# A change to a kernel

A Trainium2 kernel in Tile for eight cores. Each change is traced through the code before it is run; then its result is given, and at the end why.

## The inputs

From the reference program:

~~~python
kernel_name = 'mk_recurrent_d1_jaxref_r4_5c5fb3'
~~~

The reference program's inputs, by name, type and shape, before any split over the cores:

~~~text
L0_attn_x: bfloat16 [32, 512, 256]
L0_attn_x_proj_w: bfloat16 [64, 256]
L0_attn_dt_proj_w: bfloat16 [256, 32]
L0_attn_dt_proj_b: bfloat16 [256]
L0_attn_A_log: bfloat16 [256, 16]
L0_attn_D: bfloat16 [256]
L0_attn_x_proj_b_w: bfloat16 [64, 256]
L0_attn_dt_proj_b_w: bfloat16 [256, 32]
L0_attn_dt_proj_b_b: bfloat16 [256]
L0_attn_A_b_log: bfloat16 [256, 16]
L0_attn_D_b: bfloat16 [256]
L0_ffn_Wp1: bfloat16 [256, 128]
L0_ffn_bp1: bfloat16 [128]
L0_ffn_Wp2: bfloat16 [128, 8]
L0_ffn_bp2: bfloat16 [8]
L0_ffn_W1: bfloat16 [8, 256, 512]
L0_ffn_b1: bfloat16 [8, 512]
L0_ffn_W2: bfloat16 [8, 512, 256]
L0_ffn_b2: bfloat16 [8, 256]
L0_ffn_Wo: bfloat16 [256, 256]
L0_ffn_bo: bfloat16 [256]
~~~

## The kernel

This version passes the check below.

~~~python
import concourse.bass as bass
import concourse.tile as tile
from concourse import mybir
from concourse.kernels.custom_comms.mesh import tile_mesh_allgather_device
F32 = mybir.dt.float32
BF = mybir.dt.bfloat16
ACTF = mybir.ActivationFunctionType
ALU = mybir.AluOpType
ET = mybir.EngineType
NB, L, DI, NS, R = 4, 512, 256, 16, 32
P = "L0_attn_"
Q = "L0_ffn_"
LA = 12
CBN = 4
def input_shard_spec():
    return {"L0_attn_x": (("core_a", "core_b", "hbm"), None, None)}
def is_b(b, k, s):
    if b == 0 and k == 0 and s < 8:
        return False
    if b == 3 and k == 1 and s >= NS - 3:
        return False
    return s % 2 == 1
def kernel(tc, ins, outs):
    nc = tc.nc
    x_in, out = ins[P + "x"], outs[0]
    V, S, G, T, SY = nc.vector, nc.scalar, nc.gpsimd, nc.tensor, nc.sync
    from contextlib import ExitStack
    with ExitStack() as st:
        cst = st.enter_context(tc.sbuf_pool(name="cst", bufs=1))
        wk = st.enter_context(tc.sbuf_pool(name="wk", bufs=2))
        hp = st.enter_context(tc.sbuf_pool(name="hp", bufs=5))
        dgp = st.enter_context(tc.sbuf_pool(name="dgp", bufs=4))
        drp = st.enter_context(tc.tile_pool(name="drp", bufs=1, space=bass.MemoryType.DRAM))
        bxp = st.enter_context(tc.psum_pool(name="bxp", bufs=2))
        yp = st.enter_context(tc.psum_pool(name="yp", bufs=1))
        mp = st.enter_context(tc.psum_pool(name="mp", bufs=2))
        st.enter_context(tc.manual_schedule(engines={ET.PE, ET.Activation, ET.DVE, ET.Pool}))
        def ps(shape, dt=F32):
            return mp.tile(shape, dt, name="m", tag="m")
        xs = [cst.tile([128, 4, DI], BF, name="x%d" % b) for b in range(NB)]
        def ldx(b):
            SY.dma_start(out=xs[b][:], in_=x_in[b, :, :].rearrange("(j p) d -> p j d", p=128))
        xl = cst.tile([4, DI], BF, name="xl")
        pw = cst.tile([64, 2, DI], BF, name="pw")
        dtw = cst.tile([128, 2, 2, R], BF, name="dtw")
        al = cst.tile([128, 2, 2, NS], BF, name="al")
        dsm = cst.tile([128, 2, 2, 2], BF, name="dsm")
        wp1 = cst.tile([128, 2, 128], BF, name="wp1")
        wp2 = cst.tile([128, 8], BF, name="wp2")
        bp1 = cst.tile([128, 1], BF, name="bp1")
        bp2 = cst.tile([1, 8], BF, name="bp2")
        wo = cst.tile([128, 2, DI], BF, name="wo")
        bo = cst.tile([1, DI], BF, name="bo")
        ldx(0)
        S.dma_start(out=xl[:], in_=x_in[:, L - 1, :])
        names = (("dt_proj_w", "A_log", "D", "dt_proj_b"), ("dt_proj_b_w", "A_b_log", "D_b", "dt_proj_b_b"))
        S.dma_start(out=pw[:, 0, :], in_=ins[P + "x_proj_w"][:, :])
        SY.dma_start(out=dtw[:, :, 0, :], in_=ins[P + names[0][0]][:, :].rearrange("(h p) r -> p h r", p=128))
        S.dma_start(out=pw[:, 1, :], in_=ins[P + "x_proj_b_w"][:, :])
        SY.dma_start(out=dtw[:, :, 1, :], in_=ins[P + names[1][0]][:, :].rearrange("(h p) r -> p h r", p=128))
        S.dma_start(out=wp1[:], in_=ins[Q + "Wp1"][:, :].rearrange("(h p) d -> p h d", p=128))
        for k, (a, b_, c, d_) in enumerate(names):
            SY.dma_start(out=dsm[:, 1, k, :], in_=ins[P + d_][:].rearrange("(h p) -> p h", p=128))
        SY.dma_start(out=bp1[:], in_=ins[Q + "bp1"][:].unsqueeze(1))
        for k, (a, b_, c, d_) in enumerate(names):
            SY.dma_start(out=al[:, :, k, :], in_=ins[P + b_][:, :].rearrange("(h p) r -> p h r", p=128))
        SY.dma_start(out=wp2[:], in_=ins[Q + "Wp2"][:, :])
        SY.dma_start(out=bp2[:], in_=ins[Q + "bp2"][:].unsqueeze(0))
        for k, (a, b_, c, d_) in enumerate(names):
            SY.dma_start(out=dsm[:, 0, k, :], in_=ins[P + c][:].rearrange("(h p) -> p h", p=128))
        for b in range(1, NB):
            ldx(b)
        SY.dma_start(out=wo[:], in_=ins[Q + "Wo"][:, :].rearrange("(h p) d -> p h d", p=128))
        SY.dma_start(out=bo[:], in_=ins[Q + "bo"][:].unsqueeze(0))
        ones = cst.tile([128, 128], BF, name="ones")
        ident = cst.tile([128, 128], BF, name="ident")
        identf = cst.tile([128, 128], F32, name="identf")
        mhalf = cst.tile([128, 4], F32, name="mhalf")
        mvx = cst.tile([128, NB + 1, 4, 2], F32, name="mvx")
        rsx = cst.tile([128, NB + 1, 4], F32, name="rsx")
        pre = cst.tile([128, 1], F32, name="pre")
        V.memset(ones[:], 1.0)
        V.memset(mhalf[:], -0.5)
        V.memset(mvx[:], 1.0)
        S.activation(pre[:], mhalf[:, 0:1], ACTF.Gelu)
        G.affine_select(out=ident[:], in_=ones[:], pattern=[[1, 128]], compare_op=ALU.is_equal, fill=0.0, base=0, channel_multiplier=-1)
        G.tensor_copy(identf[:], ident[:])
        at = [cst.tile([128, 1025], BF, name="a%d" % i) for i in range(LA)]
        for t in at:
            G.memset(t[:, 0:1025:512], 0.0)
        def stats(b, js):
            bs = [wk.tile([128, 6], F32, name="bs", bufs=6) for _ in js]
            for q, j in zip(bs, js):
                V.bn_stats(q[:], xs[b][:, j, :])
            for q, j in zip(bs, js):
                V.bn_aggr(mvx[:, b, j, :], q[:])
        def rstd(b, n=4):
            v = wk.tile([128, 4], F32, name="ve")
            V.tensor_scalar(v[:, 0:n], mvx[:, b, 0:n, 1], 1e-5, None, ALU.add)
            G.tensor_tensor(rsx[:, b, 0:n], v[:, 0:n], mhalf[:, 0:n], ALU.pow)
        xn = {}
        def norm(b, j):
            if j == 0:
                xn[b] = wk.tile([128, 4, DI], BF, name="xn", tag="t2", bufs=3)
            V.tensor_scalar(xn[b][:, j, :], xs[b][:, j, :], mvx[:, b, j, 0:1], rsx[:, b, j:j + 1], ALU.subtract, ALU.mult)
        xnT = [cst.tile([128, 2, 512], BF, name="xnT%d" % b) for b in range(NB)]
        def tpose_pe(b):
            m = ps([128, 2, 4, 128], BF)
            for j in range(4):
                for h in range(2):
                    T.transpose(m[:, h, j, :], xn[b][:, j, h * 128:h * 128 + 128], ident[:])
            return m[:].rearrange("p h j t -> p h (j t)")
        Wd = [[cst.tile([128, 2, DI], BF, name="Wd%d%d" % (k, q)) for q in range(2)] for k in range(2)]
        pbT = cst.tile([128, 2, 64], BF, name="pbT")
        BC = [cst.tile([128, 4, 64], BF, name="BC%d" % b) for b in range(NB)]
        de = [[cst.tile([128, 2, 512], F32, name="de%d%d" % (b, k)) for k in range(2)] for b in range(NB)]
        uT = [[cst.tile([128, 4, DI], BF, name="uT%d%d" % (b, k)) for k in range(2)] for b in range(NB)]
        CTd = [drp.tile([32, 512], BF, name="CTd%d" % b) for b in range(NB)]
        dsf = cst.tile([128, 2, 2, 2], F32, name="dsf")
        gt = [cst.tile([128, 4, DI], BF, name="gt%d" % b) for b in range(NB)]
        def bc_pe(b):
            m = ps([128, 4, 64])
            for j in range(4):
                for h in range(2):
                    T.matmul(m[:, j, :], xnT[b][:, h, j * 128:j * 128 + 128], pbT[:, h, :], start=(h == 0), stop=(h == 1))
            return m
        def sp_pe(b, k, h):
            m = ps([128, 512])
            for q in range(2):
                for hi in range(2):
                    T.matmul(m[:], Wd[k][q][:, hi, h * 128:h * 128 + 128], xnT[b][:, hi, :], start=(q == 0 and hi == 0), stop=(q == 1 and hi == 1))
            return m
        def sp_act(m, b, k, h):
            S.activation(de[b][k][:, h, :], m[:], ACTF.Softplus, bias=dsf[:, 1, k, h:h + 1])
        def utr_pe(u):
            m = ps([128, 2, 4, 128], BF)
            for h in range(2):
                for j in range(4):
                    T.transpose(m[:, h, j, :], u[:, h, j * 128:j * 128 + 128], ident[:])
            return m
        def ut_out(b, k):
            return uT[b][k][:].rearrange("p j (h d) -> p h j d", h=2)
        def ct_pe(b):
            m = ps([32, 512])
            for h in range(2):
                T.matmul(m[:], pbT[:, h, 32:64], xnT[b][:, h, :], start=(h == 0), stop=(h == 1))
            return m
        def ct_act(m, b):
            ct = wk.tile([32, 512], BF, name="ct")
            S.activation(ct[:], m[:], ACTF.Copy)
            SY.dma_start(out=CTd[b][:], in_=ct[:])
        LR = NB
        bsl = wk.tile([128, 6], F32, name="bs", bufs=6)
        V.bn_stats(bsl[:4], xl[:])
        V.bn_aggr(mvx[:4, LR, 0, :], bsl[:4])
        rstd(LR, 1)
        stats(0, range(4))
        rstd(0)
        xln = cst.tile([4, DI], F32, name="xln")
        V.tensor_scalar(xln[:], xl[:], mvx[:4, LR, 0, 0:1], rsx[:4, LR, 0:1], ALU.subtract, ALU.mult)
        for q in range(10):
            m = ps([128, 128])
            for j in range(4):
                T.matmul(m[:], ones[:], ones[:], start=(j == 0), stop=(j == 3))
        m = ps([128, 2, 2, 32], BF)
        for h in range(2):
            for k in range(2):
                T.transpose(m[:, h, k, :], pw[32:64, k, h * 128:h * 128 + 128], ident[32:64, 32:64], tile_position=(32, 0))
        S.activation(pbT[:].rearrange("p h (q k s) -> p h k q s", q=2, k=2)[:, 0], m[:, 0].rearrange("p k (q s) -> p k q s", q=2), ACTF.Copy)
        S.activation(pbT[:].rearrange("p h (q k s) -> p h k q s", q=2, k=2)[:, 1], m[:, 1].rearrange("p k (q s) -> p k q s", q=2), ACTF.Copy)
        m = ps([32, 2, 2, 128], BF)
        for k in range(2):
            for h in range(2):
                T.transpose(m[:, k, h, :], dtw[:, h, k, :], ident[:])
        dtwT = cst.tile([32, 2, DI], BF, name="dtwT")
        S.activation(dtwT[:].rearrange("p k (h d) -> p k h d", h=2), m[:], ACTF.Copy)
        mw = []
        for k in range(2):
            m = ps([128, 2, DI])
            for hi in range(2):
                T.matmul(m[:, hi, :], pw[0:32, k, hi * 128:hi * 128 + 128], dtwT[:, k, :], start=True, stop=True)
            S.activation(Wd[k][0][:], m[:], ACTF.Copy)
            mw.append(m)
        G.tensor_copy(dsf[:, 1], dsm[:, 1])
        wp1f = cst.tile([128, 2, 128], F32, name="wp1f")
        G.tensor_copy(wp1f[:], wp1[:])
        bp1f = cst.tile([128, 1], F32, name="bp1f")
        G.tensor_copy(bp1f[:], bp1[:])
        V.tensor_tensor(Wd[0][1][:], mw[0][:], Wd[0][0][:], ALU.subtract)
        for j in range(4):
            norm(0, j)
        mt = tpose_pe(0)
        S.activation(xnT[0][:, 0, :], mt[:, 0, :], ACTF.Copy)
        V.tensor_copy(xnT[0][:, 1, :], mt[:, 1, :])
        V.tensor_tensor(Wd[1][1][:], mw[1][:], Wd[1][0][:], ALU.subtract)
        m = ps([128, 2, 4])
        for h in range(2):
            T.transpose(m[:, h, :], xln[:, h * 128:h * 128 + 128], identf[:4, :4])
        xlT = cst.tile([128, 2, 4], F32, name="xlT")
        V.tensor_copy(xlT[:], m[:])
        m = ps([128, 4])
        for h in range(2):
            T.matmul(m[:], wp1f[:, h, :], xlT[:, h, :], start=(h == 0), stop=(h == 1))
        gl = cst.tile([128, 4], F32, name="gl")
        S.activation(gl[:], m[:], ACTF.Gelu, bias=bp1f[:, 0:1])
        u = wk.tile([128, 2, 512], BF, name="u", tag="t2", bufs=3)
        sp_act(sp_pe(0, 0, 0), 0, 0, 0)
        V.tensor_tensor(u[:, 0], de[0][0][:, 0, :], xnT[0][:, 0, :], ALU.mult)
        sp_act(sp_pe(0, 0, 1), 0, 0, 1)
        V.tensor_tensor(u[:, 1], de[0][0][:, 1, :], xnT[0][:, 1, :], ALU.mult)
        mb = bc_pe(0)
        V.tensor_copy(BC[0][:], mb[:])
        mu = utr_pe(u)
        for h in range(2):
            V.tensor_copy(ut_out(0, 0)[:, h], mu[:, h])
        sp_act(sp_pe(0, 1, 0), 0, 1, 0)
        sp_act(sp_pe(0, 1, 1), 0, 1, 1)
        aneg = cst.tile([128, 2, 2, NS], F32, name="aneg")
        S.activation(aneg[:], al[:], ACTF.Exp)
        V.tensor_scalar(aneg[:], aneg[:], -1.0, None, ALU.mult)
        rt = {"W": {}}
        def consts():
            wp2f = cst.tile([128, 8], F32, name="wp2f")
            V.tensor_copy(wp2f[:], wp2[:])
            bp2f = cst.tile([1, 8], F32, name="bp2f")
            V.tensor_copy(bp2f[:], bp2[:])
            m = ps([1, 4, 8])
            for b in range(NB):
                T.matmul(m[:, b, :], gl[:, b:b + 1], wp2f[:], start=True, stop=True)
            V.tensor_copy(dsf[:, 0], dsm[:, 0])
            dsum = cst.tile([128, 2], F32, name="dsum")
            V.tensor_tensor(dsum[:], dsf[:, 0, 0, :], dsf[:, 0, 1, :], ALU.add)
            diagd = cst.tile([128, 2, 128], BF, name="diagd")
            for h in range(2):
                V.tensor_scalar(diagd[:, h, :], ident[:], dsum[:, h:h + 1], None, ALU.mult)
            rt["diagd"] = diagd
            yield
            lg = cst.tile([1, 4, 8], F32, name="lg")
            V.tensor_tensor(lg[:], m[:], bp2f[:].unsqueeze(1).to_broadcast([1, 4, 8]), ALU.add)
            mx = cst.tile([1, 4, 8], F32, name="mx")
            ix = cst.tile([1, 4, 8], mybir.dt.uint32, name="ix")
            for b in range(NB):
                V.max_with_indices(mx[:, b, :], ix[:, b, :], lg[:, b, :])
            rt["ix"] = ix
            bos = cst.tile([1, DI], BF, name="bos")
            V.tensor_scalar(bos[:], bo[:], 0.3, None, ALU.mult)
            rt["bos"] = bos
            yield
        def wload(b):
            e = nc.sync.value_load(rt["ix"][0:1, b, 0:1], min_val=0, max_val=7)
            w1 = wk.tile([128, 2, 512], BF, name="w1", bufs=3)
            w2 = wk.tile([128, 4, DI], BF, name="w2", bufs=3)
            b1 = cst.tile([128, 4], BF, name="b1_%d" % b)
            b2 = cst.tile([128, 2], BF, name="b2_%d" % b)
            SY.dma_start(out=w1[:], in_=ins[Q + "W1"][bass.ds(e, 1), :, :].rearrange("e (h p) f -> p (e h) f", p=128))
            SY.dma_start(out=w2[:], in_=ins[Q + "W2"][bass.ds(e, 1), :, :].rearrange("e (h p) f -> p (e h) f", p=128))
            SY.dma_start(out=b1[:], in_=ins[Q + "b1"][bass.ds(e, 1), :].rearrange("e (h p) -> p (e h)", p=128))
            SY.dma_start(out=b2[:], in_=ins[Q + "b2"][bass.ds(e, 1), :].rearrange("e (h p) -> p (e h)", p=128))
            b1f = cst.tile([128, 4], F32, name="b1f_%d" % b)
            b2f = cst.tile([128, 2], F32, name="b2f_%d" % b)
            rt["W"][b] = (w1, w2, b1f, b2f, b1, b2)
        hold = [False]
        state_done = set()
        def pipe(items):
            prev = None
            for pe, post in items:
                if prev:
                    prev[1](prev[0])
                prev = (pe(), post)
                yield
            prev[1](prev[0])
        def ut_items(b, k):
            u = wk.tile([128, 2, 512], BF, name="u", tag="t2", bufs=3)
            G.tensor_tensor(u[:], de[b][k][:], xnT[b][:], ALU.mult)
            return (lambda: utr_pe(u), lambda m: S.activation(ut_out(b, k), m[:], ACTF.Copy))
        def late_u(b, k):
            it = ut_items(b, k)
            yield
            yield
            yield from pipe([it])
        def background():
            yield from consts()
            u01 = ut_items(0, 1)
            for b in range(3):
                wload(b)
            yield from pipe([(lambda: ct_pe(0), lambda m: ct_act(m, 0))])
            yield
            yield from pipe([u01])
            for b in range(1, NB):
                stats(b, (0, 1))
                yield
                stats(b, (2, 3))
                yield
                rstd(b)
                yield
                if b > 1:
                    yield from tpc(b - 1)
                norm(b, 0)
                norm(b, 1)
                yield
                norm(b, 2)
                norm(b, 3)
                yield
            yield from tpc(NB - 1)
            hold[0] = True
            its = []
            for b in range(1, NB):
                for k in range(2):
                    for h in range(2):
                        its.append((lambda b=b, k=k, h=h: sp_pe(b, k, h), lambda m, b=b, k=k, h=h: sp_act(m, b, k, h)))
            yield from pipe(its)
            hold[0] = False
            state_done.add("de")
            yield
            yield from late_u(1, 0)
            for b in range(NB):
                yield from ffn(b)
                if b < NB - 1:
                    yield from late_u(b + 1, 1)
                if b < NB - 2:
                    yield from late_u(b + 2, 0)
        def tpc(b):
            def post(m):
                S.activation(xnT[b][:], m, ACTF.Copy)
            def bcpost(m):
                S.activation(BC[b][:], m[:], ACTF.Copy)
            yield from pipe([(lambda: tpose_pe(b), post)])
            yield from pipe([(lambda: bc_pe(b), bcpost), (lambda: ct_pe(b), lambda m: ct_act(m, b))])
        def ffn(b):
            if b == 1:
                wload(3)
            w1, w2, b1f, b2f, b1, b2 = rt["W"][b]
            G.tensor_copy(b1f[:], b1[:])
            G.tensor_scalar(b2f[:], b2[:], 0.3, 1.0, ALU.mult, ALU.mult)
            yield
            h1 = wk.tile([128, 4, 512], BF, name="h1", bufs=1)
            rr = wk.tile([128, 2, 512], BF, name="rr")
            def up(f):
                m = ps([128, 512])
                for h in range(2):
                    T.matmul(m[:], w1[:, h, f * 128:f * 128 + 128], xnT[b][:, h, :], start=(h == 0), stop=(h == 1))
                return m
            def down(q):
                m = ps([128, 512])
                for f in range(4):
                    T.matmul(m[:], w2[:, f, q * 128:q * 128 + 128], h1[:, f, :], start=(f == 0), stop=(f == 3))
                return m
            def gate_pe(i):
                m = ps([128, 2, DI])
                for jj in range(2):
                    j = i * 2 + jj
                    for q in range(2):
                        T.matmul(m[:, jj, :], rr[:, q, j * 128:j * 128 + 128], wo[:, q, :], start=(jj == 0 and q == 0), stop=False)
                    T.matmul(m[:, jj, :], ones[0:1, :], rt["bos"][:], start=False, stop=False)
                    for h in range(2):
                        T.matmul(m[:, jj, h * 128:h * 128 + 128], xnT[b][:, h, j * 128:j * 128 + 128], ident[:], start=False, stop=(jj == 1 and h == 1))
                return m
            tz = {}
            def gate_act(m, i):
                mm = m[:].rearrange("p a d -> p (a d)")
                th = wk.tile([128, 512], BF, name="th", tag="t1", bufs=6)
                zb = wk.tile([128, 512], BF, name="zb", tag="t1", bufs=6)
                S.activation(th[:], mm, ACTF.Tanh, scale=0.5)
                S.activation(zb[:], mm, ACTF.Copy)
                tz[i] = (th, zb)
            def gate_pool(i):
                th, zb = tz[i]
                go = gt[b][:, i * 2:i * 2 + 2, :].rearrange("p a d -> p (a d)")
                G.tensor_tensor(th[:], th[:], zb[:], ALU.mult)
                G.tensor_tensor(go, th[:], zb[:], ALU.add)
            hold[0] = True
            yield from pipe([(lambda f=f: up(f), lambda m, f=f: S.activation(h1[:, f, :], m[:], ACTF.Gelu, bias=b1f[:, f:f + 1])) for f in range(4)])
            hold[0] = False
            yield
            yield from pipe([(lambda q=q: down(q), lambda m, q=q: S.activation(rr[:, q, :], m[:], ACTF.Identity, scale=0.3, bias=b2f[:, q:q + 1])) for q in range(2)])
            yield
            yield from pipe([(lambda i=i: gate_pe(i), lambda m, i=i: gate_act(m, i)) for i in range(2)])
            yield
            gate_pool(0)
            yield
            yield
            gate_pool(1)
            yield
            state_done.add(b)
        units = [(b, k, s) for b in range(NB) for k in range(2) for s in range(NS)]
        n = len(units)
        bx_t, h_t, hT_t, pr_t, dgB, dgC, cbt, ys = {}, {}, {}, {}, {}, {}, {}, {}
        ep = [0]
        def exp():
            i = ep[0]
            b, k, s = units[i]
            o = 0 if k else 1
            for h in range(2):
                S.activation(at[i % LA][:, h * 512 + 1:h * 512 + 512], de[b][k][:, h, o:o + 511], ACTF.Exp, scale=aneg[:, h, k, s:s + 1])
            ep[0] += 1
        def pump(i, most):
            c = 0
            while ep[0] < n and ep[0] <= i + 1:
                exp()
                c += 1
            if hold[0]:
                return
            while ep[0] < n and ep[0] < i + LA and c < most and (ep[0] < 32 or "de" in state_done):
                exp()
                c += 1
        def diag(b, c, nm):
            d = dgp.tile([128, 4, 128], BF, name=nm)
            G.affine_select(out=d[:], in_=BC[b][:, :, c:c + 1].to_broadcast([128, 4, 128]), pattern=[[0, 4], [1, 128]], compare_op=ALU.is_equal, fill=0.0, base=0, channel_multiplier=-1)
            return d
        def mkB(i):
            if i < n:
                b, k, s = units[i]
                dgB[i] = diag(b, k * 16 + s, "dgB")
        def mkC(i):
            if i < n and not is_b(*units[i]):
                b, k, s = units[i]
                dgC[i] = diag(b, 32 + k * 16 + s, "dgC")
        def loadC(i):
            if i >= n or not is_b(*units[i]):
                return
            b, k, s = units[i]
            q = s // (2 * CBN)
            if (b, k, q) not in cbt:
                t = dgp.tile([128, CBN, 512], BF, name="cb", bufs=2)
                r0 = k * 16 + q * 2 * CBN
                src = CTd[b][r0 + 1:r0 + 2 * CBN:2, :]
                SY.dma_start(out=t[:], in_=src.unsqueeze(0).to_broadcast([128, CBN, 512]))
                cbt[b, k, q] = t
        def bx(i):
            if i >= n:
                return
            b, k, s = units[i]
            m = bxp.tile([128, 2, 512], F32, name="bx")
            bx_t[i] = m
            for h in range(2):
                for j in range(4):
                    T.matmul(m[:, h, j * 128:j * 128 + 128], uT[b][k][:, j, h * 128:h * 128 + 128], dgB[i][:, j, :], start=True, stop=True)
        def scan(i):
            b, k, s = units[i]
            h_t[i] = hp.tile([128, 1024], BF, name="h")
            x = bx_t[i][:].rearrange("p h t -> p (h t)")
            if k:
                V.tensor_tensor_scan(h_t[i][:][:, ::-1], at[i % LA][:, 1:1025][:, ::-1], x[:, ::-1], 0.0, ALU.mult, ALU.add)
            else:
                V.tensor_tensor_scan(h_t[i][:], at[i % LA][:, 0:1024], x, 0.0, ALU.mult, ALU.add)
        def tr(i):
            if is_b(*units[i]):
                return
            hT_t[i] = ps([128, 8, 128], BF)
            for j in range(8):
                T.transpose(hT_t[i][:, j, :], h_t[i][:, j * 128:j * 128 + 128], ident[:])
        def post(i):
            b, k, s = units[i]
            if is_b(b, k, s):
                p = hp.tile([128, 2, 512], BF, name="pr", bufs=3)
                c = cbt[b, k, s // (2 * CBN)][:, (s % (2 * CBN)) // 2, :]
                G.tensor_tensor(p[:], h_t[i][:].rearrange("p (h t) -> p h t", h=2), c.unsqueeze(1).to_broadcast([128, 2, 512]), ALU.mult)
                pr_t[i] = p
            else:
                t = hp.tile([128, 2, 4, 128], BF, name="hT", bufs=3)
                S.activation(t[:].rearrange("p h j d -> p (h j) d"), hT_t[i][:], ACTF.Copy)
                hT_t[i] = t
        def yinit(b):
            for q in range(2):
                ys[b, q] = yp.tile([128, 2, DI], F32, name="y%d" % q)
                for jj in range(2):
                    for h in range(2):
                        t0 = (q * 2 + jj) * 128
                        T.matmul(ys[b, q][:, jj, h * 128:h * 128 + 128], xnT[b][:, h, t0:t0 + 128], rt["diagd"][:, h, :], start=(jj == 0 and h == 0), stop=False)
        left = {b: n // NB for b in range(NB)}
        def cm(i):
            b, k, s = units[i]
            if left[b] == n // NB:
                yinit(b)
            left[b] -= 1
            for j in range(4):
                y = ys[b, j // 2][:, j % 2, :]
                stop = (left[b] == 0 and j % 2 == 1)
                if is_b(b, k, s):
                    for h in range(2):
                        T.matmul(y[:, h * 128:h * 128 + 128], pr_t[i][:, h, j * 128:j * 128 + 128], ident[:], start=False, stop=stop and h == 1)
                else:
                    T.matmul(y.rearrange("p (h d) -> p h d", h=2), dgC[i][:, j, :], hT_t[i][:, :, j, :], start=False, stop=stop)
        def final(b, q, eng):
            tmp = wk.tile([128, 512], F32, name="tmp")
            V.scalar_tensor_tensor(tmp[:], ys[b, q][:].rearrange("p a d -> p (a d)"), 0.5, gt[b][:, q * 2:q * 2 + 2, :].rearrange("p a d -> p (a d)"), ALU.mult, ALU.mult)
            og = wk.tile([128, 512], BF, name="og", tag="t1", bufs=6)
            eng.tensor_tensor(og[:], tmp[:], xs[b][:, q * 2:q * 2 + 2, :].rearrange("p a d -> p (a d)"), ALU.add)
            return og
        def gather(b, q, og):
            ev = wk.tile([128, 8, 512], BF, name="ev")
            tile_mesh_allgather_device(tc, ev[:], og[:], "R p f -> S p R f", replica_groups=[list(range(8))])
            for hf in range(2):
                SY.dma_start(out=out[:, :, :].rearrange("(r q) (j p) d -> q j p r d", q=4, p=128)[b, q * 2 + hf], in_=ev[:, :, hf * 256:hf * 256 + 256])
        exp()
        exp()
        for i in range(4):
            mkB(i)
        mkC(0)
        bx(0)
        bx(1)
        bg = background()
        post_ops = {}
        fin = {}
        pend = []
        for i in range(n):
            for f in post_ops.pop(i, []):
                f()
            mkB(i + 4)
            mkC(i + 1)
            loadC(i + 5)
            next(bg, None)
            if is_b(*units[i]) or 0 not in state_done:
                next(bg, None)
            pump(i, 2)
            scan(i)
            tr(i)
            bx(i + 2)
            pend.append((i + (3 if is_b(*units[i]) else 2), i))
            for e in [e for e in pend if e[0] <= i]:
                cm(e[1])
                pend.remove(e)
            post(i)
            b = units[i][0]
            if i % 32 == 31 and b < NB - 1:
                for q in range(2):
                    post_ops.setdefault(i + 4, []).append(lambda b=b, q=q: fin.__setitem__((b, q), final(b, q, G)))
                    post_ops.setdefault(i + 7 + 4 * q, []).append(lambda b=b, q=q: gather(b, q, fin[b, q]))
        for e in pend:
            cm(e[1])
        for _ in bg:
            raise AssertionError("background work left")
        b = NB - 1
        for q in range(2):
            gather(b, q, final(b, q, V))
~~~

## The check

Each version is built for the chip and then run in the instruction-level simulator with its race detector on. The run must end, and the outputs must be finite and agree with the reference within bounds. A version can fail by a data race, a semaphore race, a deadlock, NaN or inf, wrong values, a read of memory that it has not written, or a refusal by the build. The simulator fills memory that was never written with NaN and refuses most reads of bytes that still belong to an earlier tile. Tile gives a tile its slot at its first write; tiles of one tag take their slots in the order in which the code first writes them, while other ready work may be reordered; a deadlock over slots is found when the kernel is built.

## Change 1, to the kernel above

~~~diff
--- before.py
+++ after.py
@@ -11,15 +11,14 @@
 P = "L0_attn_"
 Q = "L0_ffn_"
 LA = 12
-CBN = 4
 def input_shard_spec():
     return {"L0_attn_x": (("core_a", "core_b", "hbm"), None, None)}
 def is_b(b, k, s):
-    if b == 0 and k == 0 and s < 8:
+    if b == 0 and k == 0 and s < 6:
         return False
-    if b == 3 and k == 1 and s >= NS - 3:
+    if b == NB - 1 and k == 1 and s >= NS - 3:
         return False
-    return s % 2 == 1
+    return s % 3 != 0
 def kernel(tc, ins, outs):
     nc = tc.nc
     x_in, out = ins[P + "x"], outs[0]
@@ -59,11 +58,11 @@
         S.dma_start(out=pw[:, 1, :], in_=ins[P + "x_proj_b_w"][:, :])
         SY.dma_start(out=dtw[:, :, 1, :], in_=ins[P + names[1][0]][:, :].rearrange("(h p) r -> p h r", p=128))
         S.dma_start(out=wp1[:], in_=ins[Q + "Wp1"][:, :].rearrange("(h p) d -> p h d", p=128))
-        for k, (a, b_, c, d_) in enumerate(names):
-            SY.dma_start(out=dsm[:, 1, k, :], in_=ins[P + d_][:].rearrange("(h p) -> p h", p=128))
         SY.dma_start(out=bp1[:], in_=ins[Q + "bp1"][:].unsqueeze(1))
         for k, (a, b_, c, d_) in enumerate(names):
             SY.dma_start(out=al[:, :, k, :], in_=ins[P + b_][:, :].rearrange("(h p) r -> p h r", p=128))
+        for k, (a, b_, c, d_) in enumerate(names):
+            SY.dma_start(out=dsm[:, 1, k, :], in_=ins[P + d_][:].rearrange("(h p) -> p h", p=128))
         SY.dma_start(out=wp2[:], in_=ins[Q + "Wp2"][:, :])
         SY.dma_start(out=bp2[:], in_=ins[Q + "bp2"][:].unsqueeze(0))
         for k, (a, b_, c, d_) in enumerate(names):
@@ -72,6 +71,12 @@
             ldx(b)
         SY.dma_start(out=wo[:], in_=ins[Q + "Wo"][:, :].rearrange("(h p) d -> p h d", p=128))
         SY.dma_start(out=bo[:], in_=ins[Q + "bo"][:].unsqueeze(0))
+        zt = wk.tile([128, 4, 512], BF, name="h1", bufs=1)
+        G.memset(zt[:], 0.0)
+        img = [drp.tile([16, 65536], BF, name="img%d" % k) for k in range(2)]
+        for k in (1, 0):
+            for q in range(4):
+                SY.dma_start(out=img[k][q * 4:q * 4 + 4, :].rearrange("c (p f) -> p c f", p=128), in_=zt[:])
         ones = cst.tile([128, 128], BF, name="ones")
         ident = cst.tile([128, 128], BF, name="ident")
         identf = cst.tile([128, 128], F32, name="identf")
@@ -82,7 +87,7 @@
         V.memset(ones[:], 1.0)
         V.memset(mhalf[:], -0.5)
         V.memset(mvx[:], 1.0)
-        S.activation(pre[:], mhalf[:, 0:1], ACTF.Gelu)
+        S.activation(pre[:], mhalf[:, 0:1], ACTF.Exp)
         G.affine_select(out=ident[:], in_=ones[:], pattern=[[1, 128]], compare_op=ALU.is_equal, fill=0.0, base=0, channel_multiplier=-1)
         G.tensor_copy(identf[:], ident[:])
         at = [cst.tile([128, 1025], BF, name="a%d" % i) for i in range(LA)]
@@ -149,6 +154,10 @@
             ct = wk.tile([32, 512], BF, name="ct")
             S.activation(ct[:], m[:], ACTF.Copy)
             SY.dma_start(out=CTd[b][:], in_=ct[:])
+        def warm(n):
+            m = ps([128, 128])
+            for j in range(n):
+                T.matmul(m[:], ones[:], ones[:], start=(j == 0), stop=(j == n - 1))
         LR = NB
         bsl = wk.tile([128, 6], F32, name="bs", bufs=6)
         V.bn_stats(bsl[:4], xl[:])
@@ -158,22 +167,23 @@
         rstd(0)
         xln = cst.tile([4, DI], F32, name="xln")
         V.tensor_scalar(xln[:], xl[:], mvx[:4, LR, 0, 0:1], rsx[:4, LR, 0:1], ALU.subtract, ALU.mult)
-        for q in range(10):
-            m = ps([128, 128])
-            for j in range(4):
-                T.matmul(m[:], ones[:], ones[:], start=(j == 0), stop=(j == 3))
+        warm(30)
         m = ps([128, 2, 2, 32], BF)
         for h in range(2):
             for k in range(2):
                 T.transpose(m[:, h, k, :], pw[32:64, k, h * 128:h * 128 + 128], ident[32:64, 32:64], tile_position=(32, 0))
-        S.activation(pbT[:].rearrange("p h (q k s) -> p h k q s", q=2, k=2)[:, 0], m[:, 0].rearrange("p k (q s) -> p k q s", q=2), ACTF.Copy)
-        S.activation(pbT[:].rearrange("p h (q k s) -> p h k q s", q=2, k=2)[:, 1], m[:, 1].rearrange("p k (q s) -> p k q s", q=2), ACTF.Copy)
+        for h in range(2):
+            S.activation(pbT[:].rearrange("p h (q k s) -> p h k q s", q=2, k=2)[:, h], m[:, h].rearrange("p k (q s) -> p k q s", q=2), ACTF.Copy)
         m = ps([32, 2, 2, 128], BF)
         for k in range(2):
             for h in range(2):
                 T.transpose(m[:, k, h, :], dtw[:, h, k, :], ident[:])
         dtwT = cst.tile([32, 2, DI], BF, name="dtwT")
         S.activation(dtwT[:].rearrange("p k (h d) -> p k h d", h=2), m[:], ACTF.Copy)
+        wp1f = cst.tile([128, 2, 128], F32, name="wp1f")
+        S.activation(wp1f[:], wp1[:], ACTF.Copy)
+        bp1f = cst.tile([128, 1], F32, name="bp1f")
+        S.activation(bp1f[:], bp1[:], ACTF.Copy)
         mw = []
         for k in range(2):
             m = ps([128, 2, DI])
@@ -181,17 +191,13 @@
                 T.matmul(m[:, hi, :], pw[0:32, k, hi * 128:hi * 128 + 128], dtwT[:, k, :], start=True, stop=True)
             S.activation(Wd[k][0][:], m[:], ACTF.Copy)
             mw.append(m)
+        aneg = cst.tile([128, 2, 2, NS], F32, name="aneg")
+        S.activation(aneg[:], al[:], ACTF.Exp)
         G.tensor_copy(dsf[:, 1], dsm[:, 1])
-        wp1f = cst.tile([128, 2, 128], F32, name="wp1f")
-        G.tensor_copy(wp1f[:], wp1[:])
-        bp1f = cst.tile([128, 1], F32, name="bp1f")
-        G.tensor_copy(bp1f[:], bp1[:])
-        V.tensor_tensor(Wd[0][1][:], mw[0][:], Wd[0][0][:], ALU.subtract)
+        G.tensor_scalar(aneg[:], aneg[:], -1.0, 1.0, ALU.mult, ALU.mult)
         for j in range(4):
             norm(0, j)
-        mt = tpose_pe(0)
-        S.activation(xnT[0][:, 0, :], mt[:, 0, :], ACTF.Copy)
-        V.tensor_copy(xnT[0][:, 1, :], mt[:, 1, :])
+        V.tensor_tensor(Wd[0][1][:], mw[0][:], Wd[0][0][:], ALU.subtract)
         V.tensor_tensor(Wd[1][1][:], mw[1][:], Wd[1][0][:], ALU.subtract)
         m = ps([128, 2, 4])
         for h in range(2):
@@ -203,21 +209,22 @@
             T.matmul(m[:], wp1f[:, h, :], xlT[:, h, :], start=(h == 0), stop=(h == 1))
         gl = cst.tile([128, 4], F32, name="gl")
         S.activation(gl[:], m[:], ACTF.Gelu, bias=bp1f[:, 0:1])
+        warm(8)
+        mt = tpose_pe(0)
+        S.activation(xnT[0][:, 0, :], mt[:, 0, :], ACTF.Copy)
+        V.tensor_copy(xnT[0][:, 1, :], mt[:, 1, :])
         u = wk.tile([128, 2, 512], BF, name="u", tag="t2", bufs=3)
         sp_act(sp_pe(0, 0, 0), 0, 0, 0)
         V.tensor_tensor(u[:, 0], de[0][0][:, 0, :], xnT[0][:, 0, :], ALU.mult)
+        mb = bc_pe(0)
+        V.tensor_copy(BC[0][:], mb[:])
         sp_act(sp_pe(0, 0, 1), 0, 0, 1)
         V.tensor_tensor(u[:, 1], de[0][0][:, 1, :], xnT[0][:, 1, :], ALU.mult)
-        mb = bc_pe(0)
-        V.tensor_copy(BC[0][:], mb[:])
+        sp_act(sp_pe(0, 1, 0), 0, 1, 0)
         mu = utr_pe(u)
         for h in range(2):
             V.tensor_copy(ut_out(0, 0)[:, h], mu[:, h])
-        sp_act(sp_pe(0, 1, 0), 0, 1, 0)
         sp_act(sp_pe(0, 1, 1), 0, 1, 1)
-        aneg = cst.tile([128, 2, 2, NS], F32, name="aneg")
-        S.activation(aneg[:], al[:], ACTF.Exp)
-        V.tensor_scalar(aneg[:], aneg[:], -1.0, None, ALU.mult)
         rt = {"W": {}}
         def consts():
             wp2f = cst.tile([128, 8], F32, name="wp2f")
@@ -248,8 +255,8 @@
             yield
         def wload(b):
             e = nc.sync.value_load(rt["ix"][0:1, b, 0:1], min_val=0, max_val=7)
-            w1 = wk.tile([128, 2, 512], BF, name="w1", bufs=3)
-            w2 = wk.tile([128, 4, DI], BF, name="w2", bufs=3)
+            w1 = wk.tile([128, 2, 512], BF, name="w1")
+            w2 = wk.tile([128, 4, DI], BF, name="w2")
             b1 = cst.tile([128, 4], BF, name="b1_%d" % b)
             b2 = cst.tile([128, 2], BF, name="b2_%d" % b)
             SY.dma_start(out=w1[:], in_=ins[Q + "W1"][bass.ds(e, 1), :, :].rearrange("e (h p) f -> p (e h) f", p=128))
@@ -260,7 +267,8 @@
             b2f = cst.tile([128, 2], F32, name="b2f_%d" % b)
             rt["W"][b] = (w1, w2, b1f, b2f, b1, b2)
         hold = [False]
-        state_done = set()
+        ready = {("de", 0)}
+        ffn_up = {}
         def pipe(items):
             prev = None
             for pe, post in items:
@@ -278,47 +286,45 @@
             yield
             yield
             yield from pipe([it])
+        def prep(b):
+            stats(b, (0, 1))
+            yield
+            stats(b, (2, 3))
+            yield
+            rstd(b)
+            yield
+            yield
+            for j in range(0, 4, 2):
+                norm(b, j)
+                norm(b, j + 1)
+                yield
+            yield from tpc(b)
+            ready.add(("BC", b))
+        def sp_items(b):
+            return [(lambda k=k, h=h: sp_pe(b, k, h), lambda m, k=k, h=h: sp_act(m, b, k, h)) for k in range(2) for h in range(2)]
         def background():
             yield from consts()
-            u01 = ut_items(0, 1)
-            for b in range(3):
-                wload(b)
+            wload(0)
             yield from pipe([(lambda: ct_pe(0), lambda m: ct_act(m, 0))])
-            yield
-            yield from pipe([u01])
-            for b in range(1, NB):
-                stats(b, (0, 1))
+            ready.add(("BC", 0))
+            yield from late_u(0, 1)
+            for b in range(NB):
+                if b < NB - 1:
+                    wload(b + 1)
+                    yield from prep(b + 1)
+                f = ffn(b)
+                f.send(None)
+                hold[0] = True
+                its = sp_items(b + 1) if b < NB - 1 else []
+                yield from pipe(its + ffn_up[b])
+                hold[0] = False
+                ready.add(("de", b + 1))
                 yield
-                stats(b, (2, 3))
-                yield
-                rstd(b)
-                yield
-                if b > 1:
-                    yield from tpc(b - 1)
-                norm(b, 0)
-                norm(b, 1)
-                yield
-                norm(b, 2)
-                norm(b, 3)
-                yield
-            yield from tpc(NB - 1)
-            hold[0] = True
-            its = []
-            for b in range(1, NB):
-                for k in range(2):
-                    for h in range(2):
-                        its.append((lambda b=b, k=k, h=h: sp_pe(b, k, h), lambda m, b=b, k=k, h=h: sp_act(m, b, k, h)))
-            yield from pipe(its)
-            hold[0] = False
-            state_done.add("de")
-            yield
-            yield from late_u(1, 0)
-            for b in range(NB):
-                yield from ffn(b)
+                if b < NB - 1:
+                    yield from late_u(b + 1, 0)
+                yield from f
                 if b < NB - 1:
                     yield from late_u(b + 1, 1)
-                if b < NB - 2:
-                    yield from late_u(b + 2, 0)
         def tpc(b):
             def post(m):
                 S.activation(xnT[b][:], m, ACTF.Copy)
@@ -327,12 +333,9 @@
             yield from pipe([(lambda: tpose_pe(b), post)])
             yield from pipe([(lambda: bc_pe(b), bcpost), (lambda: ct_pe(b), lambda m: ct_act(m, b))])
         def ffn(b):
-            if b == 1:
-                wload(3)
             w1, w2, b1f, b2f, b1, b2 = rt["W"][b]
             G.tensor_copy(b1f[:], b1[:])
             G.tensor_scalar(b2f[:], b2[:], 0.3, 1.0, ALU.mult, ALU.mult)
-            yield
             h1 = wk.tile([128, 4, 512], BF, name="h1", bufs=1)
             rr = wk.tile([128, 2, 512], BF, name="rr")
             def up(f):
@@ -359,29 +362,23 @@
             def gate_act(m, i):
                 mm = m[:].rearrange("p a d -> p (a d)")
                 th = wk.tile([128, 512], BF, name="th", tag="t1", bufs=6)
-                zb = wk.tile([128, 512], BF, name="zb", tag="t1", bufs=6)
                 S.activation(th[:], mm, ACTF.Tanh, scale=0.5)
-                S.activation(zb[:], mm, ACTF.Copy)
-                tz[i] = (th, zb)
-            def gate_pool(i):
-                th, zb = tz[i]
+                tz[i] = (th, mm)
+            def gate_mul(i):
+                th, mm = tz[i]
                 go = gt[b][:, i * 2:i * 2 + 2, :].rearrange("p a d -> p (a d)")
-                G.tensor_tensor(th[:], th[:], zb[:], ALU.mult)
-                G.tensor_tensor(go, th[:], zb[:], ALU.add)
-            hold[0] = True
-            yield from pipe([(lambda f=f: up(f), lambda m, f=f: S.activation(h1[:, f, :], m[:], ACTF.Gelu, bias=b1f[:, f:f + 1])) for f in range(4)])
-            hold[0] = False
+                V.scalar_tensor_tensor(go, th[:], 1.0, mm, ALU.add, ALU.mult)
+            ffn_up[b] = [(lambda f=f: up(f), lambda m, f=f: S.activation(h1[:, f, :], m[:], ACTF.Gelu, bias=b1f[:, f:f + 1])) for f in range(4)]
             yield
             yield from pipe([(lambda q=q: down(q), lambda m, q=q: S.activation(rr[:, q, :], m[:], ACTF.Identity, scale=0.3, bias=b2f[:, q:q + 1])) for q in range(2)])
             yield
-            yield from pipe([(lambda i=i: gate_pe(i), lambda m, i=i: gate_act(m, i)) for i in range(2)])
-            yield
-            gate_pool(0)
-            yield
-            yield
-            gate_pool(1)
-            yield
-            state_done.add(b)
+            for i in range(2):
+                m = gate_pe(i)
+                yield
+                gate_act(m, i)
+                yield
+                gate_mul(i)
+            ready.add(("gt", b))
         units = [(b, k, s) for b in range(NB) for k in range(2) for s in range(NS)]
         n = len(units)
         bx_t, h_t, hT_t, pr_t, dgB, dgC, cbt, ys = {}, {}, {}, {}, {}, {}, {}, {}
@@ -393,38 +390,46 @@
             for h in range(2):
                 S.activation(at[i % LA][:, h * 512 + 1:h * 512 + 512], de[b][k][:, h, o:o + 511], ACTF.Exp, scale=aneg[:, h, k, s:s + 1])
             ep[0] += 1
-        def pump(i, most):
-            c = 0
-            while ep[0] < n and ep[0] <= i + 1:
+        debt = [0.0]
+        def pump(i):
+            while ep[0] < n and ep[0] < i + LA and ("de", units[ep[0]][0]) in ready:
+                if ep[0] > i + 2 and (hold[0] or debt[0] + 1.22 > 2.4):
+                    break
                 exp()
-                c += 1
-            if hold[0]:
+                debt[0] += 1.22
+        def diag(b, c, d):
+            G.affine_select(out=d, in_=BC[b][:, :, c:c + 1].to_broadcast([128, 4, 128]), pattern=[[0, 4], [1, 128]], compare_op=ALU.is_equal, fill=0.0, base=0, channel_multiplier=-1)
+        def scatter(b, k):
+            assert ("BC", b) in ready
+            for j in range(4):
+                t = img[k][:]
+                dst = bass.AP(tensor=t.tensor, offset=t.offset + j * 128, ap=[[513, 128], [65536, 16]])
+                SY.dma_start(out=dst, in_=BC[b][:, j, k * 16:k * 16 + 16])
+        def mkB(i):
+            if i >= n or i in dgB:
                 return
-            while ep[0] < n and ep[0] < i + LA and c < most and (ep[0] < 32 or "de" in state_done):
-                exp()
-                c += 1
-        def diag(b, c, nm):
-            d = dgp.tile([128, 4, 128], BF, name=nm)
-            G.affine_select(out=d[:], in_=BC[b][:, :, c:c + 1].to_broadcast([128, 4, 128]), pattern=[[0, 4], [1, 128]], compare_op=ALU.is_equal, fill=0.0, base=0, channel_multiplier=-1)
-            return d
-        def mkB(i):
-            if i < n:
-                b, k, s = units[i]
-                dgB[i] = diag(b, k * 16 + s, "dgB")
+            b, k, s = units[i]
+            d = dgp.tile([128, 2, 4, 128], BF, name="dgB", bufs=6)
+            if b == 0 and k == 0:
+                for q in range(2):
+                    diag(b, k * 16 + s + q, d[:, q])
+            else:
+                SY.dma_start(out=d[:].rearrange("p q j t -> p q (j t)"), in_=img[k][s:s + 2, :].rearrange("q (p f) -> p q f", p=128))
+            dgB[i], dgB[i + 1] = d[:, 0], d[:, 1]
         def mkC(i):
             if i < n and not is_b(*units[i]):
                 b, k, s = units[i]
-                dgC[i] = diag(b, 32 + k * 16 + s, "dgC")
+                dgC[i] = dgp.tile([128, 4, 128], BF, name="dgC", bufs=4)
+                diag(b, 32 + k * 16 + s, dgC[i][:])
         def loadC(i):
             if i >= n or not is_b(*units[i]):
                 return
             b, k, s = units[i]
-            q = s // (2 * CBN)
+            q = s // 3
             if (b, k, q) not in cbt:
-                t = dgp.tile([128, CBN, 512], BF, name="cb", bufs=2)
-                r0 = k * 16 + q * 2 * CBN
-                src = CTd[b][r0 + 1:r0 + 2 * CBN:2, :]
-                SY.dma_start(out=t[:], in_=src.unsqueeze(0).to_broadcast([128, CBN, 512]))
+                t = dgp.tile([128, 2, 512], BF, name="cb", bufs=4)
+                r0 = k * 16 + 3 * q + 1
+                SY.dma_start(out=t[:], in_=CTd[b][r0:r0 + 2, :].unsqueeze(0).to_broadcast([128, 2, 512]))
                 cbt[b, k, q] = t
         def bx(i):
             if i >= n:
@@ -453,7 +458,7 @@
             b, k, s = units[i]
             if is_b(b, k, s):
                 p = hp.tile([128, 2, 512], BF, name="pr", bufs=3)
-                c = cbt[b, k, s // (2 * CBN)][:, (s % (2 * CBN)) // 2, :]
+                c = cbt[b, k, s // 3][:, s % 3 - 1, :]
                 G.tensor_tensor(p[:], h_t[i][:].rearrange("p (h t) -> p h t", h=2), c.unsqueeze(1).to_broadcast([128, 2, 512]), ALU.mult)
                 pr_t[i] = p
             else:
@@ -487,14 +492,15 @@
             og = wk.tile([128, 512], BF, name="og", tag="t1", bufs=6)
             eng.tensor_tensor(og[:], tmp[:], xs[b][:, q * 2:q * 2 + 2, :].rearrange("p a d -> p (a d)"), ALU.add)
             return og
+        evs = {}
         def gather(b, q, og):
             ev = wk.tile([128, 8, 512], BF, name="ev")
             tile_mesh_allgather_device(tc, ev[:], og[:], "R p f -> S p R f", replica_groups=[list(range(8))])
+            evs[b, q] = ev
+        def store(b, q):
             for hf in range(2):
-                SY.dma_start(out=out[:, :, :].rearrange("(r q) (j p) d -> q j p r d", q=4, p=128)[b, q * 2 + hf], in_=ev[:, :, hf * 256:hf * 256 + 256])
-        exp()
-        exp()
-        for i in range(4):
+                SY.dma_start(out=out[:, :, :].rearrange("(r q) (j p) d -> q j p r d", q=4, p=128)[b, q * 2 + hf], in_=evs[b, q][:, :, hf * 256:hf * 256 + 256])
+        for i in range(0, 4, 2):
             mkB(i)
         mkC(0)
         bx(0)
@@ -503,29 +509,41 @@
         post_ops = {}
         fin = {}
         pend = []
+        pump(0)
+        def at_step(i, f):
+            post_ops.setdefault(i, []).append(f)
+        at_step(6, lambda: scatter(0, 1))
+        for b in range(1, NB):
+            at_step(32 * b - 12, lambda b=b: scatter(b, 0))
+            at_step(32 * b + 2, lambda b=b: scatter(b, 1))
         for i in range(n):
+            debt[0] = max(0.0, debt[0] - 2.18)
             for f in post_ops.pop(i, []):
                 f()
-            mkB(i + 4)
+            for j in range(i // 2 * 2, i + (5 if i < 12 else 9), 2):
+                mkB(j)
             mkC(i + 1)
-            loadC(i + 5)
-            next(bg, None)
-            if is_b(*units[i]) or 0 not in state_done:
-                next(bg, None)
-            pump(i, 2)
+            loadC(i + 6)
+            pump(i)
             scan(i)
+            bx(i + 2)
             tr(i)
-            bx(i + 2)
             pend.append((i + (3 if is_b(*units[i]) else 2), i))
             for e in [e for e in pend if e[0] <= i]:
                 cm(e[1])
                 pend.remove(e)
             post(i)
+            if not is_b(*units[i]):
+                debt[0] += 0.9
+            for q in range(0 if i < 1 else 2 if hold[0] or is_b(*units[i]) else 1):
+                if next(bg, 0) is None:
+                    debt[0] += 0.45
             b = units[i][0]
             if i % 32 == 31 and b < NB - 1:
                 for q in range(2):
-                    post_ops.setdefault(i + 4, []).append(lambda b=b, q=q: fin.__setitem__((b, q), final(b, q, G)))
-                    post_ops.setdefault(i + 7 + 4 * q, []).append(lambda b=b, q=q: gather(b, q, fin[b, q]))
+                    at_step(i + 4, lambda b=b, q=q: fin.__setitem__((b, q), final(b, q, G)))
+                    at_step(i + 7 + 6 * q, lambda b=b, q=q: gather(b, q, fin[b, q]))
+                    at_step(i + 12 + 6 * q, lambda b=b, q=q: store(b, q))
         for e in pend:
             cm(e[1])
         for _ in bg:
@@ -533,3 +551,4 @@
         b = NB - 1
         for q in range(2):
             gather(b, q, final(b, q, V))
+            store(b, q)
~~~

### Trace

1. Hunks, in order.
   - `is_b` becomes `s % 3 != 0` with `s < 6` excluded for b=0, k=0. `CBN` goes.
   - The `dsm` loads move after `al`.
   - New: `zt` (tag h1, bufs=1), two DRAM tiles `img0/1` [16, 65536], and 8 zeroing DMAs.
   - The preload uses Exp. `warm` replaces the ones-matmul loop.
   - `wp1f`, `bp1f` and `aneg` move. `aneg` is negated on Pool.
   - The xnT[0], BC and `sp_pe` order changes.
   - `w1`/`w2` drop to 2 bufs.
   - The background is rewritten as `prep`, `sp_items`, `ffn_up` and `ready`. The gate drops `zb`.
   - `pump` gets a debt. `dgB` becomes a pair tile with 6 bufs, loaded from `img`, which `scatter` fills.
   - `cb` becomes [128, 2, 512] with 4 bufs. `loadC` runs at i+6. `bx` moves before `tr`.
   - Background calls move to the end of a step, none at i=0. `store` is split from `gather`.

2. Geometry of `scatter`. The AP `[[513,128],[65536,16]]` at offset `j*128` puts element (p, c) at c*65536 + p*513 + j*128. Row c read as (p f) with f=512 has its diagonal at p*512 + j*128 + p, which is the same address. The largest is 127*513 + 384 = 65535, the last element of the row. Later batches rewrite the same positions, so the off-diagonal zeros stay. The source `BC[b][:, j, k*16:k*16+16]` is [128, 16]. Shapes agree.

3. Does `scatter` precede its reads? At step 12, `mkB` runs j = 12..20, so unit 16 is first loaded there, and `scatter(0,1)` is at step 6. For b≥1, unit 32b is first loaded at step 32b−8 and its scatter is at 32b−12. Unit 32b+16 is loaded at 32b+8 and its scatter is at 32b+2. The last read of (b−1, 1), units 32b−2 and 32b−1, is traced at step 32b−10, before 32b+2. The order in the code is right.

4. Does the assert `("BC", b) in ready` hold? Background calls: none at step 0, one each at steps 1 to 6. Call 1 ends at the first yield of `consts` and call 2 at the second. Call 3 runs `wload(0)` and the `ct_pe(0)` item. Call 4 runs `ct_act` and adds ("BC", 0). That is step 4, ahead of step 6. For b=1, prep starts at call 7 and ("BC", 1) is added at call 16, which falls in step 12; the scatter is at step 20. The assert holds for both.

5. `loadC` against that same count. `loadC(i + 6)` stands before the `next(bg, 0)` loop of its step. Which unit of b=0, k=0 is the first with `is_b` true? s=6 gives 6 % 3 = 0, false. s=7 gives 1, true. So step 1 calls `loadC(7)`: q = 7 // 3 = 2, r0 = 0 + 6 + 1 = 7, and it issues `SY.dma_start(out=t[:], in_=CTd[b][r0:r0 + 2, :]...)` on rows 7 and 8 of `CTd[0]`.

6. Who writes `CTd[0]`? The only writer is `SY.dma_start(out=CTd[b][:], in_=ct[:])` inside `ct_act`, reached for b=0 only through `pipe([(lambda: ct_pe(0), lambda m: ct_act(m, 0))])` in `background`. No set-up line calls it. `pipe` runs the post of its single item on the resume after its yield, hence call 4.
   - Step 0: `range(0)`, no call.
   - Step 1: `loadC(7)` reads; then call 1.
   - Step 2: `loadC(8)` finds the key (0, 0, 2) present and reuses the tile; call 2.
   - Step 3: `loadC(9)` returns, since 9 % 3 = 0; call 3, `ct_pe` only.
   - Step 4: `loadC(10)` reads rows 10 and 11 (q=3); then call 4, the first write of `CTd[0]`.

   Two reads therefore precede the write in the code.

7. Could `hold` or `is_b` speed the calls up? `hold[0]` is False until call 16, and units 1 to 4 have s < 6, so `is_b` is False. Each step makes exactly one call. Could the scheduler move the read after the write? Dependencies follow the order in which the code records accesses, so a read recorded first makes the write wait for it, not the reverse.

8. The earlier version for comparison: its first `is_b` unit was s=9, loaded by `loadC(i + 5)` at step 4. It made two background calls per step from step 0, because `0 not in state_done`, so `ct_act(m, 0)` ran at step 1. The write led by three steps. The change pulled the read to step 1 and pushed the write to step 4.

9. What the read meets: a DRAM tile with no first write yet, so it holds unwritten bytes, which are NaN. The first to read them would be the load of `cbt[0,0,2]`, at step 1.

10. Remaining places, briefly.
   - PSUM tag m has 2 slots. The background holds at most one across `tr` (the gate tile until `gate_mul`), plus hT. In set-up both `mw` tiles are freed by the two DVE subtracts, which wait on no later PE work.
   - `gate_mul` on DVE has one PSUM tensor, `mm`, and one SBUF tensor, `th`: legal.
   - `dgB` pair p takes the slot of pair p−6, whose last `bx` was traced at an earlier step.
   - `w1` with 2 bufs: `wload(2)` follows the end of `ffn(0)`.
   - `h1` after `zt` waits only on the early zeroing DMAs.
   - `pump` always reaches unit i+2 once "de" is ready; `de` for batch 1 comes at call 24, step 16.
   - For later batches `CTd[b]` leads its loads: b=1 is written at call 16, step 12, and loaded at step 27.

11. Weighing. The read of `CTd[0]` before its only write is fixed by the order of the code and holds on every schedule; no other place shows a certain fault. The forecast is that the version fails by a read of memory not yet written, at the first `cb` load. A report as NaN or a build refusal is the less likely form.

Verdict before the run: it reads memory that it has not written, or goes out of bounds (chance of passing: 4 in 100).

### Result

The version was refused by the build.

~~~text
ValueError: Not enough space for pool "dgp" with 24 kb per partition, max_allocated=0 in MemoryType.SB. There was 22.3125 kb per partition left
Pool allocated at kernel.py:40
~~~

## Trying a fix

No step counts SBUF. The 24 kb per partition is `dgp`: `dgB` pairs 2 kb × 6 = 12, `dgC` 1 × 4 = 4, `cb` 2 × 4 = 8; 22.3125 was left, so 1.6875 is missing. The change doubled the `dgB` tile and raised its bufs from 4 to 6, adding 8 kb; dropping a `w1` and a `w2` returned only 4. Five `dgB` and three `cb` slots make 20 kb. At an even step from 14, pair i+8 then takes the slot of pair i-2, last used by `bx` at step i-3. A `cb` load for first unit u, at u-6, follows the last use three groups back, at u-8 or earlier. Step 6's early `CTd[0]` reads remain a second fault, so set-up must write it; a bare `yield` keeps the call count.

~~~diff
--- before.py
+++ after.py
@@ -226,4 +226,5 @@
             V.tensor_copy(ut_out(0, 0)[:, h], mu[:, h])
         sp_act(sp_pe(0, 1, 1), 0, 1, 1)
+        ct_act(ct_pe(0), 0)
         rt = {"W": {}}
         def consts():
@@ -306,5 +307,5 @@
             yield from consts()
             wload(0)
-            yield from pipe([(lambda: ct_pe(0), lambda m: ct_act(m, 0))])
+            yield
             ready.add(("BC", 0))
             yield from late_u(0, 1)
@@ -410,5 +411,5 @@
                 return
             b, k, s = units[i]
-            d = dgp.tile([128, 2, 4, 128], BF, name="dgB", bufs=6)
+            d = dgp.tile([128, 2, 4, 128], BF, name="dgB", bufs=5)
             if b == 0 and k == 0:
                 for q in range(2):
@@ -428,5 +429,5 @@
             q = s // 3
             if (b, k, q) not in cbt:
-                t = dgp.tile([128, 2, 512], BF, name="cb", bufs=4)
+                t = dgp.tile([128, 2, 512], BF, name="cb", bufs=3)
                 r0 = k * 16 + 3 * q + 1
                 SY.dma_start(out=t[:], in_=CTd[b][r0:r0 + 2, :].unsqueeze(0).to_broadcast([128, 2, 512]))
~~~

The pool needs 20 kb against 22.3125, leaving the same 2.3125 kb as the passing kernel. The write of `CTd[0]` now precedes `loadC(7)`, and every later background call keeps its number. Both slot cuts still release a slot before the code refills it. The open risks are the PSUM tile held across calls until `gate_mul`, and the hand-built pattern in `scatter` on a DRAM tile, neither yet reached by the build. A pass is more likely than not. Chance of passing: 72 in 100.

The patched version passed the check.

The pass confirms that `dgp` at 20 kb fits and that the version runs correctly with `CTd[0]` written in set-up; it was not run on a chip. No run tested either hunk alone, so the `CTd[0]` fault is not proven by a run. The patch cures the overflow and gives up one `dgB` pair slot and one `cb` slot; the steps at which `mkB` and `loadC` are called stay the same. The `t1` tag, whose `zb` tiles the change dropped while its `bufs` stayed at 6, may be another place to save; no run tested that.

## Why change 1 failed

The rule is the one the refusal states: a pool must fit, with all its tags times their `bufs`, in the bytes left per partition. The Trainium skill's page on SBUF puts the usable space at about 208 KiB. Before the change `dgp` asked for 16 KiB, which fitted. A second rule concerns `CTd[0]`: a read recorded before the only write cannot wait for it. Before the change, two background calls per step from step 0 put that write at step 1, and the first read came only at step 4.

On a chip. The build refuses this version, so no program exists and nothing reaches a chip.

The trace in hindsight. No step added up SBUF. Step 1 noted "`dgB` becomes a pair tile with 6 bufs" and "`cb` becomes [128, 2, 512] with 4 bufs", and step 10 took up the slots of `dgB` only for reuse. That the pools still fit was assumed, although the diff shows a net growth of 4 KiB.

Steps 5 and 6 recount correctly: `loadC(7)` at step 1 precedes the only write of `CTd[0]`, at step 4. The build stopped earlier, so that fault was never run; the patched version removes it by writing `CTd[0]` in set-up. Step 11 went wrong in its forecast of the form and in writing that "no other place shows a certain fault": the size of `dgp` is fixed by the printed shapes and is judged before any run. It called a build refusal less likely without any sum.

To carry over. When a change enlarges a tile, adds a tag or raises `bufs` in an SBUF pool, add up bytes per partition × buffers over every tag of every pool, and compare the sum with the usable space per partition. Tiles trimmed elsewhere count only for the bytes that they return.
